# A change to a kernel

A Trainium2 kernel in raw Bass. Each change is traced through the code before it is run; then its result is given, and at the end why.

## The inputs

From the reference program:

~~~python
kernel_name = 'mk_gnn_preln_d2_gnn_r64_27f813'
~~~

The reference program's inputs, by name, type and shape:

~~~text
x: float32 [256, 1024]
src: int32 [8448]
dst: int32 [8448]
edge_weight: float32 [8448]
L0_gnn_W_hh: float32 [2048, 1024]
L0_gnn_b_hh: float32 [1024]
L0_gnn_W_oo: float32 [2048, 1024]
L0_gnn_b_oo: float32 [1024]
L0_gnn_W_ho: float32 [2048, 1024]
L0_gnn_b_ho: float32 [1024]
L0_gnn_W_a: float32 [1024, 1]
L0_gnn_b_a: float32 [1]
L0_gnn_W_hn: float32 [2048, 1024]
L0_gnn_b_hn: float32 [1024]
L0_gnn_W_on: float32 [2048, 1024]
L0_gnn_b_on: float32 [1024]
L1_gnn_bias: float32 [1024]
~~~

## The kernel

This version passes the check below. Parts that the changes do not touch are left out, as marked.

~~~python
import concourse.bass as bass
from concourse import mybir
from contextlib import ExitStack
P = 128
N = 256
NT = N // P
D = 1024
KC = D // P
HALF = 512
# ... lines 10 to 43 stand in the diff
    AX = mybir.AxisListType
    h_rows = nc.dram_tensor("h_rows", (N, D), f32, kind="Internal").ap()
    p_ho = nc.dram_tensor("p_ho", (N, D), f32, kind="Internal").ap()
    q_ho = nc.dram_tensor("q_ho", (N, D), f32, kind="Internal").ap()
    p_oo = nc.dram_tensor("p_oo", (N, D), f32, kind="Internal").ap()
    q_oo = nc.dram_tensor("q_oo", (N, D), f32, kind="Internal").ap()
    by_tile = lambda t: t.rearrange("(a p) d -> p a d", p=P)
    ctx = ExitStack()
    with ctx:
        sb = lambda name, shape, dt: ctx.enter_context(nc.sbuf_tensor(name, shape, dt))
        pb = lambda name, shape, dt: ctx.enter_context(nc.psum_tensor(name, shape, dt))
        sem = lambda name: ctx.enter_context(nc.semaphore(name))
        def shared(*makes):
# ... lines 57 to 72 stand in the diff
        wa = sb("wa", [P, D], f32)
        biases = sb("biases", [LOW0 + 32, D], f32r)
        selr = sb("selr", [LOW0 + 32, BIASES], f32r)
        ids = sb("ids", [P, ET, 2], i32)
# ... lines 77 to 90 stand in the diff
        mv = sb("mv", [P, NT, 2], f32)
        sd = sb("sd", [P, NT], f32)
        rs = sb("rs", [P, NT], f32)
# ... lines 94 to 130 stand in the diff
        s_idf = sem("ids_as_float")
        s_hst, s_hg = sem("h_stored"), [sem("hsrc_in"), sem("hdst_in")]
        s_tab = [sem("p_ho_stored"), sem("q_ho_stored"), sem("p_oo_stored"), sem("q_oo_stored")]
        s_gp = [sem(f"p_rows{i}") for i in range(NP)]
        s_gq = [sem(f"q_rows{i}") for i in range(NQ)]
        s_sum, s_used = sem("rows_added"), sem("rows_used")
        s_v = sem("vector_step")
        s_h, s_hT, s_hTc, s_hTl, s_hTf = sem("h_made"), sem("hT_made"), sem("hT_high"), sem("hT_low"), sem("hT_copied")
# ... lines 139 to 158 stand in the diff
        def _(sp):
            for t in range(NT):
                sp.dma_start(xs[:, t, :], by_tile(x)[:, t, :]).then_inc(s_x[t], 16)
            def load(q):
                sp.dma_start(W[:, q % WSLOTS, :], weights[q * P:(q + 1) * P, :]).then_inc(s_w[q % WSLOTS], 16)
            sp.dma_start(ids[:, :, :], edge_ids).then_inc(s_ids, 16)
# ... lines 165 to 181 left out
            sp.wait_ge(s_tab[2], 16)
            sp.dma_start(x1[:, :, :], by_tile(x)).then_inc(s_xlo, 16)
            for n, t in enumerate(TAIL):
                sp.wait_ge(s_ylo, n + 1)
                sp.dma_start(by_tile(out)[:, t, N:D], x1[:, t, N:D]).then_inc(s_out, 16)
            for n, t in enumerate(TAIL):
                sp.wait_ge(s_o, n + 1)
                sp.dma_start(by_tile(out)[:, t, 0:N], x1[:, t, 0:N]).then_inc(s_out, 16)
# ... lines 190 to 207 stand in the diff
                                    pattern=[[-1, P]], channel_multiplier=1)
            nc.gpsimd.affine_select(out=sel[:, :], in_=sel[:, :], compare_op=ALU.not_equal, fill=1.0, base=0,
                                    pattern=[[-1, BIASES]], channel_multiplier=1).then_inc(s_pool, 1)
            pool.wait_ge(s_pool, 4)
            nc.gpsimd.affine_select(out=sel[:, :], in_=sel[:, :], compare_op=ALU.not_equal, fill=1.0, base=-LOW0,
                                    pattern=[[-1, BIASES]], channel_multiplier=1).then_inc(s_const, 1)
            pool.wait_ge(s_ids, 16)
            nc.gpsimd.tensor_copy(idf[:, :, :], ids[:, :, :]).then_inc(s_idf, 1)
# ... lines 216 to 253 left out
        def _(act):
# ... lines 255 to 272 left out
            def evac(jobs, table):
                act.wait_ge(s_wused, jobs)
                for b in range(2 * NT):
                    nc.scalar.copy(T[:, table, b // 2, b % 2 * HALF:(b % 2 + 1) * HALF], psG[:, b, :]
                                   ).then_inc(s_evac, 1)
            def store(copied, table, dram, stored):
                act.wait_ge(s_evac, copied)
                act.dma_start(by_tile(dram), T[:, table, :, :]).then_inc(stored, 16)
# ... lines 281 to 300 left out
            for r in range(4):
                highs(KC + 4 + r, KC + 5 + r)
                act.wait_ge(s_hsT, r + 1)
                nc.scalar.copy(hsT[:, r // 2, 4 * (r % 2):4 * (r % 2) + 4, :],
# ... lines 305 to 359 stand in the diff
                nc.scalar.copy(AT[:, j, :], psB[:, j, 0:N]).then_inc(s_ATc, 1)
            for n, t in enumerate(TAIL):
                act.wait_ge(s_st2, n + 1)
                nc.scalar.activation(sd[:, t:t + 1], mv[:, t, 1:2], ACT.Sqrt, bias=epst[:, 0:1]).then_inc(s_sd2, 1)
                act.wait_ge(s_nb2, n + 1)
                nc.scalar.activation(h2[:, t, :], x1[:, t, 0:N], ACT.Relu, bias=nb[:, t:t + 1],
                                     scale=rs[:, t:t + 1]).then_inc(s_h2, 1)
# ... lines 367 to 370 left out
        def _(dve):
            steps = [0]
            def mark(ins):
                steps[0] += 1
                ins.then_inc(s_v, 1)
                return steps[0]
            def chain(ins):
                dve.wait_ge(s_v, mark(ins))
# ... lines 379 to 387 left out
            nc.vector.scalar_tensor_tensor(out=nb[:, :], in0=mv[:, :, 0], scalar=-1.0, in1=rs[:, :],
                                           op0=ALU.mult, op1=ALU.mult).then_inc(s_nb, 1)
            def low(q):
# ... lines 391 to 401 stand in the diff
                nc.vector.tensor_tensor(hTl[:, 2 * b:2 * b + 2, :], hT_banks[b].rearrange("p (k n) -> p k n", n=N),
                                        hTh[:, 2 * b:2 * b + 2, :].bitcast(f32), ALU.subtract).then_inc(s_hTl, 1)
            for q in range(4, KC):
                low(q)
            dve.wait_ge(s_bh, 2)
            low_rows = slice(LOW0, LOW0 + 32)
            nc.vector.tensor_tensor(biases[low_rows, :], brow[low_rows, :], biases[low_rows, :].bitcast(f32),
# ... lines 409 to 565 stand in the diff
                nc.vector.tensor_scalar(A[:, c, :], A[:, c, :], den[:, c:c + 1], None, ALU.mult).then_inc(s_alpha, 1)
            dve.wait_ge(s_lb, 16)
            dve.wait_ge(s_xlo, 16)
            for n, t in enumerate(TAIL):
                for half in range(2):
                    cols = slice(half * HALF, (half + 1) * HALF)
                    dve.wait_ge(s_up, 2 * n + half + 1)
# ... lines 573 to 578 left out
                nc.vector.scalar_tensor_tensor(out=nb[:, t:t + 1], in0=mv[:, t, 0:1], scalar=-1.0,
                                               in1=rs[:, t:t + 1], op0=ALU.mult, op1=ALU.mult).then_inc(s_nb2, 1)
            for n, t in enumerate(TAIL):
                nc.vector.tensor_tensor(x1[:, t, N:D], x1[:, t, N:D], brep[:, N:D], ALU.add).then_inc(s_ylo, 1)
                dve.wait_ge(s_h2, n + 1)
                chain(nc.vector.tensor_tensor(x1[:, t, 0:N], x1[:, t, 0:N], brep[:, 0:N], ALU.add))
            for n, t in enumerate(TAIL):
                dve.wait_ge(s_y, n + 1)
# ... lines 587 to 603 stand in the diff
                    if b == 0:
                        pe.wait_ge(s_h, t + 1)
                    for i in range(2):
                        k = 2 * b + i
                        last = nc.tensor.transpose(hT_banks[b][:, (2 * i + t) * P:(2 * i + t + 1) * P],
# ... lines 609 to 614 stand in the diff
            def split_chunk(q, k, opened, copied):
                pe.wait_ge(s_lo, q + 1)
# ... lines 617 to 627 left out
                ins.then_inc(s_wused, 1)
            def bias(row, rows, bank, copied):
                for half in range(2):
                    free(bank + half, copied)
                    nc.tensor.matmul(psG[rows, bank + half, :],
                                     selr[:, row:row + 1].broadcast_to((LOW0 + 32, rows.stop - rows.start)),
# ... lines 634 to 655 stand in the diff
                        pe.wait_ge(s_hg[r // 2], 16)
                    if r >= 2:
                        pe.wait_ge(s_hsTc, r - 1)
                    for q in range(4):
                        kk = 4 * (r % 2) + q
                        last = nc.tensor.transpose(psB[:, r % 2, q * P:(q + 1) * P],
                                                   hs[:, r // 2, kk * P:(kk + 1) * P], ident[:, :])
# ... lines 663 to 668 stand in the diff
                for k in range(KC):
                    q = SPLIT + c * KC + k
                    chunk_in(q)
                    for half in range(2):
                        last = nc.tensor.matmul(psG[:, half, :], hsT[:, c, k, :],
# ... lines 674 to 716 stand in the diff
                    q = SPLIT + HH + j
                    s = q % WSLOTS
                    chunk_in(q)
                    if u == 0 and k == 0:
                        pe.wait_ge(s_hh, 1)
                        pe.wait_ge(s_evac, 8)
                    if u == 1 and k == 0:
                        for t in range(NT):
                            bias(4, everyone, 2 * t, 8)
                    for t in range(NT):
                        for half in range(2):
                            if u > 1 and k == 0:
                                free(2 * t + half, 4 + 4 * u)
                            last = nc.tensor.matmul(psG[:, 2 * t + half, :], hT[:, k, t * P:(t + 1) * P],
                                                    W[:, s, half * HALF:(half + 1) * HALF],
                                                    start=u != 1 and k == 0, stop=k == KC - 1, skip_group_check=True)
                    last.then_inc(s_wused, 1)
                    return
                q = SPLIT + HH + PLAIN + 2 * k
                on, hn = q % WSLOTS, (q + 1) % WSLOTS
                if k == 0:
                    for t in range(NT):
                        bias(3, everyone, 2 * t, 20)
                    bias(2, slice(0, NH), 0, 20)
                chunk_in(q)
                for half in range(2):
                    nc.tensor.matmul(psG[:, 2 + half, :], hT[:, k, P:N], W[:, on, half * HALF:(half + 1) * HALF],
                                     start=False, stop=False, skip_group_check=True)
                chunk_in(q + 1)
                for half in range(2):
                    cols = slice(half * HALF, (half + 1) * HALF)
                    nc.tensor.matmul(psG[0:NH, half, :], hT[:, k, 0:NH], W[:, hn, cols],
                                     start=False, stop=False, skip_group_check=True)
# ... lines 750 to 788 stand in the diff
                    last = nc.tensor.transpose(psB[:, j, c * P:(c + 1) * P], A[:, c, j * P:(j + 1) * P], ident[:, :])
                last.then_inc(s_AT, 1)
# ... lines 791 to 812 left out
def kernel(**inputs):
# ... lines 814 to 817 left out
    D_ = 1024
    top = lambda w: a[f"L0_gnn_W_{w}"][:D_]
    bot = lambda w: a[f"L0_gnn_W_{w}"][D_:]
    cols = lambda v: v.reshape(-1, 128).T
    both = np.stack([top("on").reshape(-1, 128, D_), top("hn").reshape(-1, 128, D_)], axis=1).reshape(-1, D_)
# ... lines 823 to 829 stand in the diff
        "bias_rows": np.ascontiguousarray(np.stack([a[f"L0_gnn_b_{w}"] for w in ("ho", "hh", "hn", "on", "oo")])),
        "w_a": np.ascontiguousarray(a["L0_gnn_W_a"].reshape(1, -1)),
# ... lines 832 to 839 left out
~~~

## The check

Each version is built for the chip and then run in the instruction-level simulator with its race detector on. The run must end, and the outputs must be finite and agree with the reference within bounds. A version can fail by a data race, a semaphore race, a deadlock, NaN or inf, wrong values, a read of memory that it has not written, or a refusal by the build. The simulator fills memory that was never written with NaN and refuses most reads of bytes that still belong to an earlier tile. The race detector takes semaphore waits and drains, with what follows from them, as order. Queue order serves between TensorE's matmuls and transposes, except in the row-tile case below; on another engine it does not order a compute instruction's write after an earlier compute instruction's read, whatever the distance. It also counts as data races, when nothing orders them, two engines on one PSUM bank and 32-partition quadrant, reads included; two matmuls from different row tiles of one tiling mode into one bank and quadrant; and two Pool instructions in which different Q7 cores both read or both write the same 16 partitions, the cores being counted from each operand's start partition. A wait on an engine's compute instruction covers its earlier compute instructions. Most reads of SBUF or PSUM bytes last written under another tensor's name are refused, padding included.

## Change 1, to the kernel above

~~~diff
--- before.py
+++ after.py
@@ -10,34 +10,49 @@
 E = 8448
 ET = E // P
 NH = 64
-GT = 6
-GROUPS = ET // GT
 OO_TILES = 5
-MIXED = 8
-TILE0 = [1 + OO_TILES + GT * g for g in range(MIXED)] + [0] + [1 + OO_TILES + GT * g for g in range(MIXED, GROUPS - 1)]
-GATHERED = [t for g in range(GROUPS) for t in range(TILE0[g], TILE0[g] + GT) if t != 0]
+BEFORE_OO = 48
+HO = list(range(1 + OO_TILES, ET))
+OO = list(range(1, 1 + OO_TILES))
+LOT = 3
+HH_LOT = 2
+def lots():
+    end = len(HO) - LOT
+    parts = [HO[i:i + LOT] for i in range(0, BEFORE_OO, LOT)] + [OO[:LOT], OO[LOT:]]
+    parts += [HO[i:i + LOT] for i in range(BEFORE_OO, end, LOT)] + [HO[end:end + 2], HO[end + 2:]]
+    parts.insert(HH_LOT, [0])
+    return parts
+LOTS = lots()
+NLOTS = len(LOTS)
+EARLY = list(range(1 + OO_TILES))
+ENTRY = [len(EARLY) + sum(map(len, LOTS[:g])) for g in range(NLOTS + 1)]
+COUNTED = EARLY + [t for lot in LOTS for t in lot if t > OO_TILES]
+NTH = {t: i for i, t in enumerate(COUNTED)}
+LTH = {t: i for i, t in enumerate(t for lot in LOTS for t in lot)}
+LAST_OO = [OO[-1] in lot for lot in LOTS].index(True)
+GATHERED = [t for lot in LOTS for t in lot if t != 0]
 PLACE = {t: i for i, t in enumerate(GATHERED)}
 WSLOTS = 4
-NP = 11
-NQ = 12
-RING = 3
+NP = 12
+NQ = 8
+RING = 9
+WRING = 6
+LRING = 6
 SPLIT = 2 * KC
 HH = 2 * KC
 PLAIN = 4 * KC
 JOBS = 5 * KC
 CHUNKS = SPLIT + HH + PLAIN + 2 * KC
-PRE = 4
-STEP = 4
+JOBS_IN = [0] * (HH_LOT + 1) + [2] * (JOBS // 2) + [0] * (NLOTS - HH_LOT - 1 - JOBS // 2)
 BIASES = 5
 LOW0 = 32
 NEG = -3.0e38
 EPS = 1e-5
 TAIL = (1, 0)
-FAN_FIRST = 4
 def uses_before(q):
     gone = q - WSLOTS
     return gone + 1 if gone < SPLIT + HH + PLAIN else SPLIT + HH + PLAIN + (gone - SPLIT - HH - PLAIN) // 2 + 1
-def gnn_block(nc, x, edge_ids, dst_row, edge_w, weights, bias_rows, w_a, b_a, l1_bias, out):
+def gnn_block(nc, x, edge_ids, edge_w, weights, bias_rows, w_a, b_a, l1_bias, out):
     f32, f32r, bf16, i32 = mybir.dt.float32, mybir.dt.float32r, mybir.dt.bfloat16, mybir.dt.int32
     ALU = mybir.AluOpType
     ACT = mybir.ActivationFunctionType
@@ -57,16 +72,19 @@
             with ExitStack() as part:
                 return [part.enter_context(nc.sbuf_tensor(*m)) for m in makes]
         _, hsT = shared(("t_low", [P, 2, NT, D], f32), ("hsT", [P, 2, KC, P], f32))
+        _, inv_few = shared(("t_one", [P, NT, D], f32), ("inv_few", [P, 2, NT, N], f32))
         x1, AT, Wd, h2, h2T = shared(("x1", [P, NT, D], f32), ("AT", [P, NT, N], f32), ("Wd", [P, NT, N], f32),
                                      ("h2", [P, NT, N], f32), ("h2T", [P, NT, N], f32))
         T = sb("T", [P, 4, NT, D], f32)
-        brep, ohs_end, ohd_end = shared(("brep", [P, D], f32), ("ohs_end", [P, GT, N], bf16),
-                                        ("ohd_end", [P, GT, N], f32r))
+        brep, inv, off, Z, Ex = shared(("brep", [P, D], f32), ("inv", [P, NT, N], f32), ("off", [P, NT, N], f32),
+                                       ("Z", [P, NT, N], f32), ("Ex", [P, NT, N], f32))
         W = sb("W", [P, WSLOTS, D], f32)
         hT = sb("hT", [P, KC, N], f32)
         Wh, Wl, hTh, hTl = shared(("Wh", [P, WSLOTS, D], f32r), ("Wl", [P, WSLOTS, D], f32r),
                                   ("hTh", [P, KC, N], f32r), ("hTl", [P, KC, N], f32r))
         Gq = sb("Gq", [P, NQ, D], f32)
+        RW = sb("RW", [P, WRING, 2, N], f32r)
+        RL = sb("RL", [P, LRING, 2, N], f32r)
         xs, h = shared(("xs", [P, NT, D], f32), ("h", [P, NT, D], f32))
         _, hs = shared(("gp_low", [P, NP - 2, D], f32), ("hs", [P, 2, D], f32))
         Gp = sb("Gp", [P, NP, D], f32)
@@ -77,14 +95,10 @@
         idf = sb("idf", [P, ET, 2], f32)
         ewh = sb("ewh", [P, ET], f32r)
         ewl = sb("ewl", [P, ET], f32r)
-        dstb = sb("dstb", [P, E], bf16)
-        brow, ew, one = shared(("brow", [LOW0 + 32, D], f32), ("ew", [P, ET], f32), ("one", [1, P], bf16))
-        eqT = sb("eqT", [P, 2, NT, GT * P], bf16)
-        negm = sb("negm", [P, NT, GT * P], bf16)
+        brow, ew = shared(("brow", [LOW0 + 32, D], f32), ("ew", [P, ET], f32))
         sel = sb("sel", [LOW0 + 32, BIASES], f32)
         ident = sb("ident", [P, P], f32)
         iota = sb("iota", [P, N], f32)
-        pid = sb("pid", [P, NT], f32)
         zero = sb("zero", [P, HALF], bf16)
         bar = sb("bar", [P, 1], f32)
         st = sb("st", [P, NT, 2, 6], f32)
@@ -94,37 +108,29 @@
         nb = sb("nb", [P, NT], f32)
         epst = sb("epst", [P, 1], f32)
         warm = sb("warm", [P, 1], f32)
-        lg = sb("lg", [P, 2, GT], f32)
-        lg0 = sb("lg0", [P, 1], f32)
+        lg = sb("lg", [P, 2, LOT], f32)
+        lgh = sb("lgh", [P, 2, LOT], f32r)
+        lgl = sb("lgl", [P, 2, LOT], f32r)
+        few = sb("few", [P, 2, NT, N], f32)
+        L_few = sb("L_few", [P, 2, NT, N], f32)
         mx = sb("mx", [P, 2, NT], f32)
-        mres = sb("mres", [P, 2, NT], f32)
-        msp = sb("msp", [P, NT, 3], bf16)
-        mg = sb("mg", [P, GT], f32)
-        ed = sb("ed", [P, 2, GT + NT], f32)
-        ex = sb("ex", [P, 2, GT + NT], f32)
-        exh = sb("exh", [P, 2, GT], f32r)
-        exl = sb("exl", [P, 2, GT], f32r)
+        nm = sb("nm", [P, 2, NT], f32)
+        ed = sb("ed", [P, NT], f32)
+        fall = sb("fall", [P, NT], f32)
         ohd = sb("ohd", [P, RING, N], f32r)
-        ohs = sb("ohs", [P, RING, N], bf16)
-        R = sb("R", [P, RING, 4, N], f32r)
+        ohs = sb("ohs", [P, RING, N], f32r)
         A = sb("A", [P, NT, N], f32)
         den = sb("den", [P, NT], f32)
         psG = pb("psG", [P, 4, HALF], f32)
         psB = pb("psB", [P, 2, HALF], f32)
         psA = pb("psA", [P, NT, N], f32)
         psW = pb("psW", [P, NT, N], f32)
-        end_place = lambda i, part: R[:, i // 2, 2 * (i % 2) + part, :]
-        psM = psB[:, 0, GT // 2 * P:GT // 2 * P + 3 * GT]
-        rowsB = psB[:, :, 0:GT // 2 * P]
+        psC = psB[:, 0, :].rearrange("p (c n) -> p c n", n=N)
+        psF = psB[:, 1, :].rearrange("p (c n) -> p c n", n=N)
         whole = lambda ps: ps[:, :, :].rearrange("p c n -> p (c n)")
         hT_banks = [psB[:, 0, :], psB[:, 1, :], whole(psA), whole(psW)]
-        fan = [slice(c, min(c + HALF, E)) for c in range(0, E, HALF)]
-        def fan_bank(m):
-            bank = psG[:, m, :] if m < FAN_FIRST else whole(psA)
-            return bank[:, 0:fan[m].stop - fan[m].start]
-        s_one, s_fan, s_fanc = sem("ones_made"), sem("dst_fanned"), sem("dst_copied")
         s_x = [sem(f"x_in{t}") for t in range(NT)]
-        s_ids, s_ew, s_wa, s_small, s_dstb = map(sem, ("ids_in", "ew_in", "wa_in", "small_in", "dstb_in"))
+        s_ids, s_ew, s_wa, s_small = map(sem, ("ids_in", "ew_in", "wa_in", "small_in"))
         s_w = [sem(f"w_in{i}") for i in range(WSLOTS)]
         s_hi, s_lo, s_wused = sem("w_high_made"), sem("w_low_made"), sem("w_used")
         s_lb, s_const, s_eps, s_pool = sem("l1_bias_in"), sem("const_made"), sem("eps_made"), sem("pool_step")
@@ -139,20 +145,19 @@
         s_hsT, s_hsTc = sem("hsT_made"), sem("hsT_copied")
         s_evac = sem("unit_copied")
         s_ewh, s_bh, s_bl = sem("weights_high"), sem("biases_high"), sem("biases_low")
-        s_hh = sem("hh_logit")
-        s_lg, s_bc, s_m, s_mg = sem("logits_ready"), sem("logit_rows"), sem("max_ready"), sem("edge_max")
-        s_ed, s_ex, s_exs = sem("exp_in"), sem("exp_out"), sem("exp_split")
-        s_ohs, s_oh, s_prod, s_ohu = sem("src_onehot"), sem("dst_onehot"), sem("src_products"), sem("onehot_used")
-        s_oh_end, s_prod_end, s_end = sem("end_onehots"), sem("end_products"), sem("end_used")
-        s_acc, s_alpha = sem("group_added"), sem("A_over_den")
+        s_hh, s_split = sem("hh_logit"), sem("logits_split")
+        s_ohs, s_ohd = sem("src_onehot"), sem("dst_onehot")
+        s_wprod, s_lprod = sem("weight_products"), sem("logit_products")
+        s_counted, s_placed = sem("edges_counted"), sem("logits_placed")
+        s_few, s_Lfew = sem("few_counts_copied"), sem("few_logits_copied")
+        s_ef, s_exf = sem("few_exp_in"), sem("few_exp_out")
+        s_ed, s_ex, s_fall = sem("exp_in"), sem("exp_out"), sem("max_fall_out")
+        s_alpha = sem("A_over_den")
         s_xlo, s_ylo = sem("x_again"), sem("tail_columns_ready")
         s_AT, s_ATc, s_up = sem("AT_made"), sem("AT_copied"), sem("update_made")
         s_Wd, s_st2, s_sd2, s_nb2, s_h2 = sem("Wd_copied"), sem("var2"), sem("std2"), sem("norm2"), sem("h2_made")
         s_h2T, s_h2Tc, s_y, s_o, s_out = sem("h2T_made"), sem("h2T_copied"), sem("y_made"), sem("out_ready"), sem("out_stored")
         s_var, s_sd, s_nb = sem("var1"), sem("std1"), sem("norm1")
-        s_ind = sem("onehotT_ready")
-        RUN = GT * (GROUPS - 1)
-        LAST = GROUPS - 1
         ALL_JOBS = SPLIT + HH + JOBS
         block = ctx.enter_context(nc.Block())
         @block.sync
@@ -190,18 +195,12 @@
             sp.wait_ge(s_out, 16 * 2 * NT)
         @block.gpsimd
         def _(pool):
-            pool.dma_start(dstb[0:1, :], dst_row).then_inc(s_dstb, 16)
-            nc.gpsimd.memset(one[:, :], 1.0).then_inc(s_one, 1)
             nc.gpsimd.memset(epst[:, :], EPS).then_inc(s_eps, 1)
             nc.gpsimd.memset(ident[:, :], 0.0).then_inc(s_pool, 1)
             nc.gpsimd.memset(sel[:, :], 0.0).then_inc(s_pool, 1)
             nc.gpsimd.memset(brow[:, :], 0.0).then_inc(s_pool, 1)
             nc.gpsimd.memset(zero[:, :], 0.0)
-            nc.gpsimd.memset(A[:, :, :], 0.0)
-            nc.gpsimd.memset(mx[:, 1, :], NEG)
             nc.gpsimd.iota(iota[:, :], pattern=[[1, N]], base=0, channel_multiplier=0,
-                           allow_small_or_imprecise_dtypes=True)
-            nc.gpsimd.iota(pid[:, :], pattern=[[P, NT]], base=0, channel_multiplier=1,
                            allow_small_or_imprecise_dtypes=True)
             pool.wait_ge(s_pool, 3)
             nc.gpsimd.affine_select(out=ident[:, :], in_=ident[:, :], compare_op=ALU.not_equal, fill=1.0, base=0,
@@ -305,55 +304,64 @@
                                psB[:, r % 2, :].rearrange("p (k e) -> p k e", e=P)).then_inc(s_hsTc, 1)
             evac(2 * KC, 1)
             store(8, 1, q_ho, s_tab[1])
-            def product(n, tile, par, k, parts, source):
-                col = slice(tile, tile + 1)
-                factors = [exh[:, par, k:k + 1], exl[:, par, k:k + 1], ewh[:, col], ewl[:, col]]
-                for i in parts:
-                    last = nc.scalar.activation(R[:, n % RING, i, :], source, ACT.Copy, scale=factors[i].bitcast(f32))
-                last.then_inc(s_prod, 1)
-            def products(g, k0, k1):
-                for k in range(k0, k1):
-                    n = GT * g + k
-                    act.wait_ge(s_ohs, n + 1)
-                    if k == 0:
-                        act.wait_ge(s_exs, g + 1)
-                    product(n, TILE0[g] + k, g % 2, k, range(4), ohs[:, n % RING, :])
-            def exps(g):
-                act.wait_ge(s_ed, g + 1)
-                nc.scalar.activation(ex[:, g % 2, :], ed[:, g % 2, :], ACT.Exp).then_inc(s_ex, 1)
-            exps(0)
-            for g in range(LAST):
-                products(g, 0, 4)
-                if g + 1 < LAST:
-                    exps(g + 1)
-                products(g, 4, GT)
-                if g == 0:
-                    act.wait_ge(s_tab[0], 16)
-                    evac(SPLIT + HH + KC, 0)
-                    store(12, 0, p_oo, s_tab[2])
-                elif g == 2:
-                    act.wait_ge(s_tab[1], 16)
-                    evac(SPLIT + HH + 2 * KC, 1)
-                    store(16, 1, q_oo, s_tab[3])
-                elif g == 4:
-                    evac(SPLIT + HH + 3 * KC, 2)
-                elif g == 6:
-                    evac(SPLIT + HH + 4 * KC, 3)
-            for k in range(GT):
-                act.wait_ge(s_oh_end, k + 1)
-                act.wait_ge(s_ohu, RUN + k - RING + 1)
-                product(RUN + k, TILE0[LAST] + k, LAST % 2, k, (2, 3), ohs_end[:, k, :])
-            exps(LAST)
-            act.wait_ge(s_exs, GROUPS)
-            for k in range(GT):
-                act.wait_ge(s_ohu, RUN + GT)
-                for part, val in enumerate((exh, exl)):
-                    last = nc.scalar.activation(end_place(k, part), ohs_end[:, k, :], ACT.Copy,
-                                                scale=val[:, LAST % 2, k:k + 1].bitcast(f32))
-                last.then_inc(s_prod_end, 1)
+            def weight_products(first, tiles):
+                for i, t in enumerate(tiles):
+                    w = NTH[t]
+                    act.wait_ge(s_ohs, first + i + 1)
+                    if w >= WRING:
+                        act.wait_ge(s_counted, w - WRING + 1)
+                    for half, val in enumerate((ewh, ewl)):
+                        last = nc.scalar.activation(RW[:, w % WRING, half, :], ohs[:, (first + i) % RING, :].bitcast(f32),
+                                                    ACT.Copy, scale=val[:, t:t + 1].bitcast(f32))
+                    last.then_inc(s_wprod, 1)
+            def logit_products(g):
+                act.wait_ge(s_split, g + 1)
+                for i, t in enumerate(LOTS[g]):
+                    n = LTH[t]
+                    if n >= LRING:
+                        act.wait_ge(s_placed, n - LRING + 1)
+                    for half, val in enumerate((lgh, lgl)):
+                        last = nc.scalar.activation(RL[:, n % LRING, half, :],
+                                                    ohs[:, (ENTRY[g] + i) % RING, :].bitcast(f32), ACT.Copy,
+                                                    scale=val[:, g % 2, i:i + 1].bitcast(f32))
+                    last.then_inc(s_lprod, 1)
+            def lot_weights(g):
+                if LOTS[g][0] > OO_TILES:
+                    weight_products(ENTRY[g], LOTS[g])
+            weight_products(0, EARLY)
+            for kind, seen in enumerate((1, len(EARLY))):
+                act.wait_ge(s_counted, seen)
+                nc.scalar.copy(few[:, kind, :, :], psC).then_inc(s_few, 1)
+            lot_weights(0)
+            done = 0
+            for g in range(NLOTS):
+                if g + 1 < NLOTS:
+                    lot_weights(g + 1)
+                logit_products(g)
+                if g == HH_LOT or g == LAST_OO:
+                    act.wait_ge(s_placed, LTH[LOTS[g][-1]] + 1)
+                    nc.scalar.copy(L_few[:, g // LAST_OO, :, :], psF).then_inc(s_Lfew, 1)
+                done += JOBS_IN[g]
+                if g - LAST_OO == 2:
+                    act.wait_ge(s_ef, 1)
+                    for c in range(NT):
+                        nc.scalar.activation(L_few[:, :, c, :], L_few[:, :, c, :], ACT.Exp, bias=nm[:, 0, c:c + 1]
+                                             ).then_inc(s_exf, 1)
+                if JOBS_IN[g] and done % KC == 0 and done < JOBS:
+                    u = done // KC - 1
+                    if u < 2:
+                        act.wait_ge(s_tab[u], 16)
+                    evac(SPLIT + HH + done, u)
+                    if u < 2:
+                        store(12 + 4 * u, u, (p_oo, q_oo)[u], s_tab[2 + u])
+            act.wait_ge(s_tab[3], 16)
+            act.wait_ge(s_ed, 1)
+            for c in range(NT):
+                nc.scalar.activation(Ex[:, c, :], Z[:, c, :], ACT.Exp, bias=nm[:, 1, c:c + 1]).then_inc(s_ex, 1)
+            act.wait_ge(s_ed, 2)
+            nc.scalar.activation(fall[:, :], ed[:, :], ACT.Exp).then_inc(s_fall, 1)
             nc.scalar.activation(warm[:, :], epst[:, :], ACT.Sqrt)
-            act.wait_ge(s_tab[3], 16)
-            act.wait_ge(s_ohu, RUN + GT)
+            act.wait_ge(s_counted, ET)
             nc.scalar.copy(Wd[:, :, :], psW[:, :, :]).then_inc(s_Wd, 1)
             for j in range(NT):
                 act.wait_ge(s_AT, j + 1)
@@ -391,11 +399,6 @@
                 dve.wait_ge(s_hi, q + 1)
                 nc.vector.tensor_tensor(Wl[:, q % WSLOTS, :], W[:, q % WSLOTS, :], Wh[:, q % WSLOTS, :].bitcast(f32),
                                         ALU.subtract).then_inc(s_lo, 1)
-            def fan_copy(m):
-                dve.wait_ge(s_fan, m + 1)
-                nc.vector.tensor_copy(dstb[:, fan[m]], fan_bank(m)).then_inc(s_fanc, 1)
-            for m in range(FAN_FIRST):
-                fan_copy(m)
             for b in range(4):
                 low(b)
                 dve.wait_ge(s_hTc, b + 1)
@@ -409,157 +412,118 @@
                                     ALU.subtract).then_inc(s_bl, 1)
             for k in range(KC):
                 low(KC + k)
-                fan_copy(FAN_FIRST + k)
-            for m in range(FAN_FIRST + KC, len(fan)):
-                fan_copy(m)
             dve.wait_ge(s_ewh, 1)
             chain(nc.vector.tensor_tensor(ewl[:, :], ew[:, :], ewh[:, :].bitcast(f32), ALU.subtract))
-            dve.wait_ge(s_fanc, len(fan))
             dve.wait_ge(s_wa, 16)
             dve.wait_ge(s_small, 48)
             dve.wait_ge(s_const, 1)
             dve.wait_ge(s_idf, 1)
             def onehot(n, tile):
-                if n >= RING:
-                    dve.wait_ge(s_ohu, n + 1 - RING)
+                if RING <= n < RING + len(EARLY):
+                    dve.wait_ge(s_counted, n + 1 - RING)
+                elif n >= RING:
+                    dve.wait_ge(s_placed, n + 1 - RING - len(EARLY))
                 nc.vector.tensor_scalar(ohs[:, n % RING, :], iota[:, :], idf[:, tile, 0:1], None, ALU.is_equal
                                         ).then_inc(s_ohs, 1)
                 nc.vector.tensor_scalar(ohd[:, n % RING, :], iota[:, :], idf[:, tile, 1:2], None, ALU.is_equal
-                                        ).then_inc(s_oh, 1)
+                                        ).then_inc(s_ohd, 1)
             def total(i):
                 dve.wait_ge(s_gp[i % NP], 16 * (i // NP + 1))
                 dve.wait_ge(s_gq[i % NQ], 16 * (i // NQ + 1))
                 nc.vector.tensor_tensor(Gp[:, i % NP, :], Gp[:, i % NP, :], Gq[:, i % NQ, :], ALU.add).then_inc(s_sum, 1)
-            def logit(i, par, k):
+            def logit(i, col):
                 dve.wait_ge(s_sum, i + 1)
                 nc.vector.scalar_tensor_tensor(out=Gp[:, i % NP, :], in0=Gp[:, i % NP, :], scalar=0.0, in1=wa[:, :],
-                                               op0=ALU.max, op1=ALU.mult, accum_out=lg[:, par, k:k + 1]
-                                               ).then_inc(s_used, 1)
-            def sums(g, k0, k1):
-                for k in range(k0, k1):
-                    if TILE0[g] + k:
-                        total(PLACE[TILE0[g] + k])
-            def rows(g, k0, k1):
-                for k in range(k0, k1):
-                    if TILE0[g] + k:
-                        logit(PLACE[TILE0[g] + k], g % 2, k)
+                                               op0=ALU.max, op1=ALU.mult, accum_out=col).then_inc(s_used, 1)
+            def hh_logit(col):
+                dve.wait_ge(s_wused, SPLIT + HH)
+                both = psG[:, 0:2, :].rearrange("p b d -> p (b d)")
+                nc.vector.scalar_tensor_tensor(out=both, in0=both, scalar=0.0, in1=wa[:, :], op0=ALU.max, op1=ALU.mult,
+                                               accum_out=col).then_inc(s_hh, 1)
+            def lot_onehots(g, k0, k1):
+                if g < NLOTS:
+                    for k in range(k0, min(k1, len(LOTS[g]))):
+                        onehot(ENTRY[g] + k, LOTS[g][k])
+            def lot_start(g):
+                if g < NLOTS and LOTS[g][0]:
+                    total(PLACE[LOTS[g][0]])
+            def lot_logits(g):
+                for k, t in enumerate(LOTS[g]):
+                    if t and k:
+                        total(PLACE[t])
+                    lot_onehots(g + 1, k, k + 1 if k + 1 < len(LOTS[g]) else LOT)
+                    col = lg[:, g % 2, k:k + 1]
+                    if t:
+                        logit(PLACE[t], col)
                     else:
-                        chain(nc.vector.tensor_copy(lg[:, g % 2, k:k + 1], lg0[:, :]))
-            def logits(g):
-                dve.wait_ge(s_used, PLACE[TILE0[g] + GT - 1] + 1)
-                nc.vector.tensor_scalar(lg[:, g % 2, :], lg[:, g % 2, :], bar[:, 0:1], None, ALU.add).then_inc(s_lg, 1)
-            def running_max(g):
-                par = g % 2
-                dsts = dstb[:, TILE0[g] * P:(TILE0[g] + GT) * P]
+                        hh_logit(col)
+            def lot_split(g):
+                size = len(LOTS[g])
+                if LOTS[g][0]:
+                    dve.wait_ge(s_used, PLACE[LOTS[g][-1]] + 1)
+                else:
+                    dve.wait_ge(s_hh, 1)
+                if g >= 2:
+                    dve.wait_ge(s_lprod, LTH[LOTS[g - 2][-1]] + 1)
+                chain(nc.vector.tensor_scalar(lgh[:, g % 2, 0:size], lg[:, g % 2, 0:size], bar[:, 0:1], None, ALU.add))
+                nc.vector.scalar_tensor_tensor(out=lgl[:, g % 2, 0:size], in0=lg[:, g % 2, 0:size], scalar=bar[:, 0:1],
+                                               in1=lgh[:, g % 2, 0:size].bitcast(f32), op0=ALU.add, op1=ALU.subtract
+                                               ).then_inc(s_split, 1)
+            def few_max():
+                dve.wait_ge(s_tab[3], 16)
+                dve.wait_ge(s_few, 2)
+                chain(nc.vector.tensor_scalar(inv_few[:, :, :, :], few[:, :, :, :], 1.0, None, ALU.max))
+                chain(nc.vector.reciprocal(inv_few[:, :, :, :], inv_few[:, :, :, :]))
+                dve.wait_ge(s_Lfew, 2)
+                chain(nc.vector.tensor_tensor(L_few[:, :, :, :], L_few[:, :, :, :], inv_few[:, :, :, :], ALU.mult))
+                chain(nc.vector.tensor_scalar(inv_few[:, :, :, :], few[:, :, :, :], 0.5, NEG, ALU.is_lt, ALU.mult))
+                chain(nc.vector.tensor_tensor(L_few[:, :, :, :], L_few[:, :, :, :], inv_few[:, :, :, :], ALU.add))
                 for c in range(NT):
-                    nc.vector.tensor_scalar(eqT[:, par, c, :], dsts, pid[:, c:c + 1], None, ALU.is_equal
-                                            ).then_inc(s_ind, 1)
-                    masked = mark(nc.vector.tensor_scalar(negm[:, c, :], dsts, pid[:, c:c + 1], NEG, ALU.not_equal,
-                                                          ALU.mult))
-                dve.wait_ge(s_v, masked)
-                dve.wait_ge(s_bc, g + 1)
-                for c in range(NT):
-                    largest = mark(nc.vector.tensor_tensor_reduce(
-                        out=negm[:, c, :].rearrange("p (a e) -> p a e", a=2), in0=rowsB,
-                        in1=negm[:, c, :].rearrange("p (a e) -> p a e", a=2), scale=1.0,
-                        scalar=mx[:, 1 - par, c:c + 1], op0=ALU.add, op1=ALU.max, accum_out=mx[:, par, c:c + 1]))
-                dve.wait_ge(s_v, largest)
-                nc.vector.tensor_tensor(ed[:, par, GT:GT + NT], mx[:, 1 - par, :], mx[:, par, :], ALU.subtract)
-                chain(nc.vector.tensor_copy(msp[:, :, 0], mx[:, par, :]))
-                chain(nc.vector.tensor_tensor(mres[:, 0, :], mx[:, par, :], msp[:, :, 0], ALU.subtract))
-                chain(nc.vector.tensor_copy(msp[:, :, 1], mres[:, 0, :]))
-                chain(nc.vector.tensor_tensor(mres[:, 1, :], mres[:, 0, :], msp[:, :, 1], ALU.subtract))
-                nc.vector.tensor_copy(msp[:, :, 2], mres[:, 1, :]).then_inc(s_m, 1)
-            def below_max(g):
-                dve.wait_ge(s_mg, g + 1)
-                chain(nc.vector.tensor_reduce(mg[:, :], psM.rearrange("p (t s) -> p t s", s=3), AX.X, ALU.add))
-                nc.vector.tensor_tensor(ed[:, g % 2, 0:GT], lg[:, g % 2, :], mg[:, :], ALU.subtract).then_inc(s_ed, 1)
-            def split_exp(g):
-                dve.wait_ge(s_ex, g + 1)
-                chain(nc.vector.tensor_copy(exh[:, g % 2, :], ex[:, g % 2, 0:GT]))
-                nc.vector.tensor_tensor(exl[:, g % 2, :], ex[:, g % 2, 0:GT], exh[:, g % 2, :].bitcast(f32), ALU.subtract
-                                        ).then_inc(s_exs, 1)
-            def add(g, whole_row=False):
-                if g < LAST:
-                    dve.wait_ge(s_ohu, GT * (g + 1))
-                else:
-                    dve.wait_ge(s_end, GT)
-                if g:
-                    dve.wait_ge(s_acc, g)
-                for c in range(NT):
-                    last = nc.vector.scalar_tensor_tensor(out=A[:, c, :], in0=A[:, c, :],
-                                                          scalar=ex[:, g % 2, GT + c:GT + c + 1], in1=psA[:, c, :],
-                                                          op0=ALU.mult, op1=ALU.add,
-                                                          **({"accum_out": den[:, c:c + 1]} if whole_row else {}))
-                last.then_inc(s_acc, 1)
-            sums(0, 0, 1)
-            for k in range(1, GT):
-                sums(0, k, k + 1)
-                rows(0, k - 1, k)
-            rows(0, GT - 1, GT)
-            logits(0)
-            sums(1, 0, 1)
-            running_max(0)
-            rows(1, 0, 1)
-            dve.wait_ge(s_wused, SPLIT + HH)
-            nc.vector.scalar_tensor_tensor(out=psG[:, 0:2, :].rearrange("p b d -> p (b d)"),
-                                           in0=psG[:, 0:2, :].rearrange("p b d -> p (b d)"), scalar=0.0,
-                                           in1=wa[:, :], op0=ALU.max, op1=ALU.mult, accum_out=lg0[:, 0:1]
-                                           ).then_inc(s_hh, 1)
-            sums(1, 1, 2)
-            below_max(0)
-            rows(1, 1, 2)
-            sums(1, 2, 3)
-            split_exp(0)
-            rows(1, 2, 3)
-            for k in range(3, GT):
-                sums(1, k, k + 1)
-                rows(1, k, k + 1)
-            logits(1)
-            for g in range(LAST - 1):
-                tile0, far = TILE0[g], g + 2
-                sums(far, 0, 1)
-                if g:
-                    add(g - 1)
-                onehot(GT * g, tile0)
-                rows(far, 0, 1)
-                running_max(g + 1)
-                onehot(GT * g + 1, tile0 + 1)
-                onehot(GT * g + 2, tile0 + 2)
-                sums(far, 1, 2)
-                onehot(GT * g + 3, tile0 + 3)
-                rows(far, 1, 2)
-                sums(far, 2, 3)
-                below_max(g + 1)
-                rows(far, 2, 3)
-                sums(far, 3, 4)
-                onehot(GT * g + 4, tile0 + 4)
-                rows(far, 3, 4)
-                sums(far, 4, 5)
-                onehot(GT * g + 5, tile0 + 5)
-                split_exp(g + 1)
-                rows(far, 4, 5)
-                sums(far, 5, 6)
-                rows(far, 5, 6)
-                logits(far)
-            g = LAST - 1
-            add(g - 1)
-            for k in range(RING):
-                onehot(GT * g + k, TILE0[g] + k)
+                    last = mark(nc.vector.tensor_reduce(mx[:, 0, c:c + 1], L_few[:, :, c, :], AX.XY, ALU.max))
+                dve.wait_ge(s_v, last)
+                nc.vector.tensor_scalar(nm[:, 0, :], mx[:, 0, :], -1.0, None, ALU.mult).then_inc(s_ef, 1)
+            def few_sums():
+                dve.wait_ge(s_exf, NT)
+                chain(nc.vector.tensor_tensor(L_few[:, :, :, :], L_few[:, :, :, :], few[:, :, :, :], ALU.mult))
+                chain(nc.vector.tensor_tensor(A[:, :, :], L_few[:, 0, :, :], L_few[:, 1, :, :], ALU.add))
+            for n, t in enumerate(EARLY):
+                onehot(n, t)
+            lot_onehots(0, 0, LOT)
+            lot_start(0)
+            for g in range(NLOTS):
+                lot_logits(g)
+                lot_start(g + 1)
+                lot_split(g)
+                if g - LAST_OO == 2:
+                    few_max()
+                elif g - LAST_OO == 3:
+                    few_sums()
             dve.wait_ge(s_wused, ALL_JOBS)
-            for k in range(GT):
-                tile = TILE0[LAST] + k
-                nc.vector.tensor_scalar(ohs_end[:, k, :], iota[:, :], idf[:, tile, 0:1], None, ALU.is_equal)
-                nc.vector.tensor_scalar(ohd_end[:, k, :], iota[:, :], idf[:, tile, 1:2], None, ALU.is_equal
-                                        ).then_inc(s_oh_end, 1)
-            running_max(LAST)
-            for k in range(RING, GT):
-                onehot(GT * g + k, TILE0[g] + k)
-            below_max(LAST)
-            split_exp(LAST)
-            add(g)
-            add(LAST, whole_row=True)
-            dve.wait_ge(s_acc, GROUPS)
+            dve.wait_ge(s_counted, ET)
+            chain(nc.vector.tensor_scalar(inv[:, :, :], psC, 1.0, None, ALU.max))
+            chain(nc.vector.reciprocal(inv[:, :, :], inv[:, :, :]))
+            chain(nc.vector.tensor_scalar(off[:, :, :], psC, 0.5, NEG, ALU.is_lt, ALU.mult))
+            dve.wait_ge(s_placed, ET)
+            for c in range(NT):
+                scaled = mark(nc.vector.tensor_tensor(Z[:, c, :], psA[:, c, :], inv[:, c, :], ALU.mult))
+            for c in range(NT):
+                dve.wait_ge(s_v, scaled - NT + 1 + c)
+                largest = mark(nc.vector.tensor_tensor_reduce(out=Z[:, c, :], in0=Z[:, c, :], in1=off[:, c, :], scale=1.0,
+                                                              scalar=mx[:, 0, c:c + 1], op0=ALU.add, op1=ALU.max,
+                                                              accum_out=mx[:, 1, c:c + 1]))
+            dve.wait_ge(s_v, largest)
+            nc.vector.tensor_scalar(nm[:, 1, :], mx[:, 1, :], -1.0, None, ALU.mult).then_inc(s_ed, 1)
+            nc.vector.tensor_tensor(ed[:, :], mx[:, 0, :], mx[:, 1, :], ALU.subtract).then_inc(s_ed, 1)
+            for c in range(NT):
+                dve.wait_ge(s_ex, c + 1)
+                scaled = mark(nc.vector.tensor_tensor(Ex[:, c, :], Ex[:, c, :], psC[:, c, :], ALU.mult))
+            dve.wait_ge(s_fall, 1)
+            for c in range(NT):
+                dve.wait_ge(s_v, scaled - NT + 1 + c)
+                summed = mark(nc.vector.scalar_tensor_tensor(out=A[:, c, :], in0=A[:, c, :], scalar=fall[:, c:c + 1],
+                                                             in1=Ex[:, c, :], op0=ALU.mult, op1=ALU.add,
+                                                             accum_out=den[:, c:c + 1]))
+            dve.wait_ge(s_v, summed)
             chain(nc.vector.tensor_scalar(den[:, :], den[:, :], 0.5, None, ALU.max))
             chain(nc.vector.reciprocal(den[:, :], den[:, :]))
             for c in range(NT):
@@ -587,17 +551,6 @@
                 nc.vector.tensor_tensor(x1[:, t, 0:N], x1[:, t, 0:N], (psW, psA)[t][:, 0, :], ALU.add).then_inc(s_o, 1)
         @block.tensor
         def _(pe):
-            def fan_out(m):
-                if m == FAN_FIRST:
-                    pe.wait_ge(s_hTl, 3)
-                    pe.wait_ge(s_hTf, 3)
-                elif m > FAN_FIRST:
-                    pe.wait_ge(s_fanc, m)
-                nc.tensor.matmul(fan_bank(m), one[:, :], dstb[0:1, fan[m]], start=True, stop=True).then_inc(s_fan, 1)
-            pe.wait_ge(s_one, 1)
-            pe.wait_ge(s_dstb, 16)
-            for m in range(FAN_FIRST):
-                fan_out(m)
             pe.wait_ge(s_const, 1)
             for b in range(4):
                 for t in range(NT):
@@ -609,6 +562,8 @@
                                                    h[:, t, k * P:(k + 1) * P], ident[:, :])
                     if t == NT - 1:
                         last.then_inc(s_hT, 1)
+            def clear(bank):
+                nc.tensor.matmul(bank, zero[:, 0:P], zero[:, :], start=True, stop=False, skip_group_check=True)
             def free(bank, copied):
                 if copied is not None:
                     pe.wait_ge(s_evac, copied + bank + 1)
@@ -634,22 +589,20 @@
                                      biases[:, half * HALF:(half + 1) * HALF], start=True, stop=False,
                                      skip_group_check=True)
             everyone = slice(0, P)
-            pe.wait_ge(s_fanc, FAN_FIRST)
             for k in range(KC):
                 if k % 2 == 0:
                     pe.wait_ge(s_hTl, k // 2 + 1)
                 split_chunk(k, k, False, None)
                 if k == 4:
                     pe.wait_ge(s_hTf, 4)
-                    nc.tensor.matmul(whole(psW), zero[:, 0:P], zero[:, :], start=True, stop=False,
-                                     skip_group_check=True)
+                    clear(whole(psW))
+                    clear(whole(psA))
             pe.wait_ge(s_bl, 1)
             pe.wait_ge(s_bh, 2)
             bias(0, everyone, 0, 0)
             bias(0, everyone, 2, 0)
             for k in range(KC):
                 split_chunk(KC + k, k, True, None)
-                fan_out(FAN_FIRST + k)
                 r = k
                 if r < 4:
                     if r % 2 == 0:
@@ -663,6 +616,41 @@
                     last.then_inc(s_hsT, 1)
             def chunk_in(q):
                 pe.wait_ge(s_w[q % WSLOTS], 16 * (q // WSLOTS + 1))
+            def place(maps, bank, slot):
+                for c in range(NT):
+                    for m in maps:
+                        ins = nc.tensor.matmul(bank[:, c, :], ohd[:, slot, c * P:(c + 1) * P], m,
+                                               start=False, stop=False, skip_group_check=True)
+                return ins
+            def count(first, tiles):
+                for i, t in enumerate(tiles):
+                    slot, w = (first + i) % RING, NTH[t]
+                    pe.wait_ge(s_ohs, first + i + 1)
+                    pe.wait_ge(s_ohd, first + i + 1)
+                    if t == 1:
+                        pe.wait_ge(s_few, 1)
+                    elif t == HO[0]:
+                        pe.wait_ge(s_few, 2)
+                    if t <= 1 or t == HO[0]:
+                        clear(psB[:, 0, :])
+                    place([ohs[:, slot, :]], psC, slot)
+                    pe.wait_ge(s_wprod, w + 1)
+                    place([RW[:, w % WRING, half, :] for half in range(2)], psW, slot).then_inc(s_counted, 1)
+            def lot_count(g):
+                if g < NLOTS and LOTS[g][0] > OO_TILES:
+                    count(ENTRY[g], LOTS[g])
+            def lot_place(g):
+                for i, t in enumerate(LOTS[g]):
+                    n = LTH[t]
+                    if t == 0:
+                        clear(psB[:, 1, :])
+                    elif t == 1:
+                        pe.wait_ge(s_Lfew, 1)
+                        clear(psB[:, 1, :])
+                    bank = psF if t <= OO_TILES else psA
+                    pe.wait_ge(s_lprod, n + 1)
+                    place([RL[:, n % LRING, half, :] for half in range(2)], bank, (ENTRY[g] + i) % RING
+                          ).then_inc(s_placed, 1)
             pe.wait_ge(s_hsTc, 4)
             bias(1, everyone, 0, 4)
             for c in range(2):
@@ -674,43 +662,8 @@
                                                 W[:, q % WSLOTS, half * HALF:(half + 1) * HALF],
                                                 start=False, stop=c == 1 and k == KC - 1, skip_group_check=True)
                     last.then_inc(s_wused, 1)
-                    m = FAN_FIRST + KC + c * KC + k
-                    if m < len(fan):
-                        fan_out(m)
-            def spread(g):
-                pe.wait_ge(s_lg, g + 1)
-                for k in range(GT):
-                    a, q = divmod(k, GT // 2)
-                    last = nc.tensor.matmul(psB[:, a, q * P:(q + 1) * P],
-                                            lg[:, g % 2, k:k + 1].broadcast_to((P, P)), ident[:, :],
-                                            start=True, stop=True)
-                last.then_inc(s_bc, 1)
-            def edge_max(g):
-                pe.wait_ge(s_ind, (g + 1) * 2)
-                pe.wait_ge(s_m, g + 1)
-                for k in range(GT):
-                    for c in range(NT):
-                        last = nc.tensor.matmul(psM[:, 3 * k:3 * k + 3], eqT[:, g % 2, c, k * P:(k + 1) * P],
-                                                msp[:, c, :], start=c == 0, stop=c == NT - 1)
-                last.then_inc(s_mg, 1)
-            def clear(g):
-                if g:
-                    pe.wait_ge(s_acc, g)
-                else:
-                    pe.wait_ge(s_fanc, len(fan))
-                nc.tensor.matmul(whole(psA), zero[:, 0:P], zero[:, :], start=True, stop=False, skip_group_check=True)
-            def place(n, parts, dst):
-                pe.wait_ge(s_prod, n + 1)
-                for c in range(NT):
-                    for q in parts:
-                        ins = nc.tensor.matmul((psA if q < 2 else psW)[:, c, :], dst[:, c * P:(c + 1) * P],
-                                               R[:, n % RING, q, :], start=False, stop=False, skip_group_check=True)
-                ins.then_inc(s_ohu, 1)
-            def places(g, k0, k1):
-                for k in range(k0, k1):
-                    n = GT * g + k
-                    pe.wait_ge(s_oh, n + 1)
-                    place(n, range(4), ohd[:, n % RING, :])
+                    if k % 2 and c * KC + k >= 5:
+                        count((c * KC + k - 5) // 2, EARLY[(c * KC + k - 5) // 2:(c * KC + k - 5) // 2 + 1])
             def job(j):
                 u, k = divmod(j, KC)
                 if u < 4:
@@ -750,39 +703,14 @@
                     last = nc.tensor.matmul(psG[NH:P, half, :], hT[:, k, NH:P], W[:, on, cols],
                                             start=False, stop=False, skip_group_check=True)
                 last.then_inc(s_wused, 1)
-            spread(0)
-            for j in range(PRE):
-                job(j)
-                if j == 0:
-                    edge_max(0)
-            spread(1)
+            lot_count(0)
             pe.wait_ge(s_hTf, 4)
-            for g in range(LAST - 1):
-                jobs = iter(range(PRE + STEP * g, PRE + STEP * (g + 1)))
-                job(next(jobs))
-                clear(g)
-                places(g, 0, 3)
-                edge_max(g + 1)
-                job(next(jobs))
-                places(g, 3, GT)
-                job(next(jobs))
-                spread(g + 2)
-                job(next(jobs))
-            g = LAST - 1
-            clear(g)
-            places(g, 0, RING)
-            edge_max(LAST)
-            places(g, RING, GT)
-            for k in range(GT):
-                place(RUN + k, (2, 3), ohd_end[:, k, :])
-            clear(LAST)
-            for k in range(GT):
-                pe.wait_ge(s_prod_end, k + 1)
-                for c in range(NT):
-                    for part in range(2):
-                        ins = nc.tensor.matmul(psA[:, c, :], ohd_end[:, k, c * P:(c + 1) * P], end_place(k, part),
-                                               start=False, stop=False, skip_group_check=True)
-                ins.then_inc(s_end, 1)
+            jobs = iter(range(JOBS))
+            for g in range(NLOTS):
+                for _ in range(JOBS_IN[g]):
+                    job(next(jobs))
+                lot_count(g + 1)
+                lot_place(g)
             for j in range(NT):
                 for c in range(NT):
                     pe.wait_ge(s_alpha, c + 1)
@@ -823,7 +751,6 @@
     arrays = {
         "x": a["x"],
         "edge_ids": np.ascontiguousarray(np.stack([cols(a["src"]), cols(a["dst"])], axis=2)),
-        "dst_row": np.ascontiguousarray(a["dst"].reshape(1, -1)),
         "edge_w": np.ascontiguousarray(cols(a["edge_weight"])),
         "weights": np.ascontiguousarray(np.concatenate(
             [top("ho"), bot("ho"), top("hh"), bot("hh"), top("oo"), bot("oo"), bot("hn"), bot("on"), both])),
~~~

### Trace

1. The diff, hunk by hunk.
 - Constants: LOTS replace groups. NP=12, NQ=8, RING=9, WRING=LRING=6, and JOBS_IN is new.
 - Allocation A: `inv_few` goes under T; `inv, off, Z, Ex` go under W; RW and RL follow Gq.
 - Allocation B: `dstb`, `one`, `eqT`, `negm` and `pid` go. `brow, ew = shared(...)` is now followed directly by `sel`, `ident`, `iota`, `zero`.
 - Small buffers: lgh, lgl, few, L_few, nm and fall are new, and ohs becomes f32r. psC and psF are the psB banks.
 - Semaphores: s_counted, s_placed, s_wprod, s_lprod, s_split, s_few, s_Lfew, s_ef, s_exf and s_fall are new.
 - Pool: the dst_row load, the `one`, `A` and `mx` memsets and the `pid` iota go.
 - ACT: weight and logit products, few copies, exps.
 - DVE: the fan copies go; one-hots, lot logits, few_max and a final softmax come in.
 - PE: fan_out goes; psA is cleared early; count, lot_count and lot_place are added.
 - Host: dst_row is dropped.

2. Lots. HO is 6..65 (60 tiles) and end=57. There are 16 lots of three, [1,2,3], [4,5], three more threes, a two and a one, plus [0] at index 2, so NLOTS=24. LAST_OO=18. JOBS_IN has 3+20+1=24 entries and gives 40 jobs = JOBS. The counts agree.

3. One-hot ring. Does slot reuse at n=9..14 wait properly? `s_counted, n + 1 - RING` gives 1..6, the six EARLY entries. For n=15, `s_placed` >= 1 frees lot entry 0; n=71 waits for 57 and reuses entry 62, which is lot entry 56. PE reaches each increment after s_wprod or s_lprod, so ACT's reads are covered as well.

4. Does lot_place of tiles 0..5 lack a wait on s_ohd? It waits for `s_lprod`. ACT got there after `s_split, g + 1`, and DVE issued that split after the one-hots of lot g, so the one-hots are covered.

5. PSUM. `clear(whole(psA))` and psW's clear at k==4 follow split_chunk(4), whose `s_lo` >= 5 comes after DVE's last hT_banks read; `s_hTf, 4` covers ACT. psC is cleared at t=0, 1 and 6, the last two after s_few 1 and 2. psF's second clear waits for s_Lfew 1. Banks 0 and 1 of psB are separate, so ACT's copies meet no PE write.

6. Deadlock at the tight places. PE's jobs 32 and 33 at g=19 need s_evac 24. ACT's fourth evac follows logit_products(18) and the L_few copy, and the copy needs PE's lot_place(18), already issued. At g=20 ACT waits for s_ef, and few_max follows lot_split(20), whose s_lprod wait is for lot 18. One-hots of lot 22 need s_placed 56, inside lot 19 (54..56). No cycle shows.

7. The softmax. Equal (dst, src) pairs of one kind share a logit, so sum/count restores it, and count times exp restores the weight. Empty cells become NEG, and an empty row gives exp(0) times count 0. DVE's steps are chained or waited for on s_v. The values are finite.

8. Aliases, using `shared`: its inner ExitStack frees its tensors on return, so the next allocation starts at the same bytes. x1 under T, brep under W and Wh under Gq depend on this.
 - inv_few is T bytes 8..12 KiB, table 1; `s_tab[3]` precedes it.
 - inv, off, Z and Ex lie in W slots 1 and 2; `s_wused, ALL_JOBS` precedes them.
 - RW and RL lie over hTh and hTl; ACT waited for `s_wused` 16 in evac(2*KC,1).

9. What now covers `brow, ew`? Formerly `eqT`, 2*2*768*2 = 6144 bytes, followed and covered 4096+264+256 = 4616 bytes; it was first written long after the biases were split. The diff deletes eqT and negm but keeps `shared` on brow and ew. The next lines are `sel = sb(...)`, `ident`, `iota`, `zero`. So sel takes about bytes 0..20 of brow, ident the next 512, iota 1024, zero 1024 (padding aside). All lie inside brow's 4096 bytes on partitions 0..63.

10. Are these lifetimes apart? Pool issues `memset(ident[:, :], 0.0)`, `memset(sel[:, :], 0.0)`, `memset(brow[:, :], 0.0)` and `memset(zero[:, :], 0.0)`, then iota, with the first wait, `pool.wait_ge(s_pool, 3)`, after them. The brow memset overwrites sel and ident's first 64 partitions, and zero and iota then write inside brow, with neither a semaphore wait nor a drain between these writes. The Trainium skill states for GPSIMD that consecutive Pool instructions are no barrier between Q7 cores; here each core meets its own partitions, so that page does not by itself settle these writes. The stated race rule counts waits and drains as order and grants queue order only to TensorE.

11. Do later accesses make it worse? After s_pool 3 the affine_select on ident reads bytes last written under brow's name. The loading of the bias rows into brow is in left-out lines, but DVE reads `brow[low_rows, :]`, rows 32..63 across all 1024 columns, while ident, iota and zero stay live for transposes, one-hots and clears. No wait could reconcile those lifetimes.

12. Space: about 12 KiB is added under RW, RL and Gp net of Gq, some 25 KiB goes with dstb, eqT and negm, and the rings grow. The exact total is not formed, since some hidden lines might allocate.

13. Weighing. Lots, rings, banks and softmax close. The brow alias is certain on every schedule. The first conflict met is Pool's unordered overlapping memsets (ident or sel against brow, then zero and iota); next is a read under another name in affine_select, and after that corrupted constants. The forecast is a data race, with a refused foreign read as the nearest alternative.

Verdict before the run: it fails with a data race (chance of passing: 5 in 100).

### Result

The version failed with a data race.

~~~text
RaceCondition: Single-core race (core 0)
WRITE(brow) without proper synchronization with prior op READ(epst) which is Activation instruction #1, but this WRITE is only synchronized with Activation instructions through #0.
Prior Instruction I-767 : ACT Activation wait:S[eps_made]>=1 out=[dt.float32@warm_set:[[1, 128], [1, 1]]] in=[dt.float32@epst_set:[[1, 128], [1, 1]], 0, 1, 0] func=ActivationFunctionType.Sqrt 
Current Instruction I-235 :  PL Memset out=[dt.float32@brow_set:[[1024, 64], [1, 1024]]] mode=Const constant=0  update:S[pool_step]++1
~~~

## Trying a fix

Step 9 found the fault. `epst`, read by the ACT Sqrt into `warm`, also lies inside the 4096 bytes of `brow` that Pool's memset I-235 writes. A repair must give `brow` and `ew` bytes of their own; waits could not separate them from live constants.

~~~diff
--- before.py
+++ after.py
@@ -96,5 +96,6 @@
         ewh = sb("ewh", [P, ET], f32r)
         ewl = sb("ewl", [P, ET], f32r)
-        brow, ew = shared(("brow", [LOW0 + 32, D], f32), ("ew", [P, ET], f32))
+        brow = sb("brow", [LOW0 + 32, D], f32)
+        ew = sb("ew", [P, ET], f32)
         sel = sb("sel", [LOW0 + 32, BIASES], f32)
         ident = sb("ident", [P, P], f32)
~~~

With private bytes, the `brow` memset and the loads into `brow` and `ew` meet no constant. Space is the new risk: with rows padded to 32 bytes, the printed allocations come to 209952 bytes per partition, below the usable space of about 208 KiB and equal to the same tally for the passing version. A second race among the new rings and softmax may have been hidden, but their printed waits close, so a pass is likelier. Chance of passing: 77 in 100.

The patched version passed the check.

The run confirms that giving `brow` and `ew` private bytes is enough for the check; the patched version was not run on a chip. The word "must" before the run is too strong: bytes shared with a buffer that is first written only after the last use of `brow` and `ew` would also serve, as those of `eqT` did in the passing kernel. The patch cures the overlap and adds no wait. It gives up only the reuse of those bytes. That the total fits is confirmed by the build, while the forecast's 209952 is a tally of printed allocations. Its mention of loads into `brow` rests on left-out lines. The other printed `shared` groups show no such slip.

## Why change 1 failed

The check's rule decides: on an engine other than TensorE, a compute write that follows a compute read of the same bytes needs a wait or a drain between them, and across two engines, as here, the writing engine needs a wait that covers the read. Pool's `s_eps` increment releases ACT's read, but Pool waits for nothing from ACT before it issues the `brow` memset.

In the passing kernel `eqT` covered the whole group and was first written after the bias splits.

A chip would be harmed: besides the race, the memset puts 0 over EPS on partitions 0..63 while `sd` still uses `epst`. The size of the error was not run.

The trace in hindsight. The forecast was right, with the right overlap. Step 9 decided it: "The diff deletes eqT and negm but keeps `shared` on brow and ew." It stopped its list at `zero`, so `epst`, near byte 2720 of the group without padding, was missed.

Step 13 is false: "The first conflict met is Pool's unordered overlapping memsets". The reported conflict is Pool's write against ACT's read; Pool's earlier memsets of `ident` and `sel` were not reported.

These counts hold: 24 lots, `LAST_OO` 18, 40 jobs, ring waits 1..6 and 57, and 4616 against 6144. The patched version's pass settles the lots, rings, banks and softmax in the simulator. What fills `brow` rested on left-out lines. The foreign-name read in step 11 follows from printed lines, but the run did not report it.

To carry over. When a change deletes, shrinks or moves the buffer that was allocated right after a `shared` group, lay out in bytes what now falls there, through every small constant up to the group's end, and check each one's readers and writers on all engines against the group's writes and reads, from its first write to its last use.
